# A change to a kernel

A Trainium2 kernel in raw Bass. Each change is traced through the code before it is run; then its result is given, and at the end why.

## The inputs

The reference program's inputs, by name, type and shape:

~~~text
x: float32 [32, 112, 256]
ctx_1024: float32 [32, 375, 256]
L0_attn_W_qkv: float32 [256, 768]
L0_attn_W_out: float32 [256, 256]
L0_xattn_Wq: float32 [256, 256]
L0_xattn_Wkv: float32 [256, 512]
L0_xattn_Wo: float32 [256, 256]
L0_xattn_rel_bias: float32 [32, 16]
L0_ffn_router_w: float32 [8, 256]
L0_ffn_gate_w: float32 [8, 256, 512]
L0_ffn_gate_b: float32 [8, 512]
L0_ffn_up_w: float32 [8, 256, 512]
L0_ffn_up_b: float32 [8, 512]
L0_ffn_down_w: float32 [8, 512, 256]
L0_ffn_down_b: float32 [8, 256]
~~~

## The kernel

This version passes the check below. Parts that the changes do not touch are left out, as marked.

~~~python
from contextlib import ExitStack
import numpy as np
import concourse.bass as bass
from concourse import mybir
F32 = mybir.dt.float32
I32 = mybir.dt.int32
U32 = mybir.dt.uint32
ALU = mybir.AluOpType
ACT = mybir.ActivationFunctionType
AX = mybir.AxisListType
P = 128
H, DH = 16, 16
HG = 4
NG = H // HG
HP = 32
WINDOW = 64
BUCKETS, MAX_EXACT = 32, 8
LARGE = [12, 16, 23, 32, 46, 64, 91]
EPS = 1e-5
MASKED = -1e30
def bucket(rel):
    n = abs(rel)
    return BUCKETS // 2 * (rel > 0) + (n if n < MAX_EXACT else MAX_EXACT + sum(n >= x for x in LARGE))
def constants(S, T, E, NBLK):
    one_hot = np.zeros((BUCKETS, S + T - 1), np.float32)
    for u in range(S + T - 1):
        one_hot[bucket(u - (S - 1)), u] = 1.0
    i, j = np.arange(S)[:, None], np.arange(S)[None, :]
    window = np.where((j <= i) & (j > i - WINDOW), 0.0, MASKED).astype(np.float32)
    head_mask = np.zeros((P, P // DH), np.float32)
    head_mask[np.arange(P), np.arange(P) // DH] = 1.0
    before = (i < j).astype(np.float32)
    return {
        "c_one_hot": one_hot, "c_window": window, "c_head_mask": head_mask, "c_before": before,
        "c_ident": np.eye(P, dtype=np.float32),
        "c_iota": np.broadcast_to(np.arange(max(NBLK, E), dtype=np.float32), (P, max(NBLK, E))).copy(),
        "c_row": np.arange(P, dtype=np.int32)[:, None].copy(),
    }
FRONT = (["xT", "qk", "v"] + [f"{k}{g}" for g in range(NG) for k in ("sc", "pt", "pv")]
         + ["ot", "on", "wo", "x2T", "q2", "c0", "c1", "k0", "k1", "v0", "v1"])
TAIL = ["ot", "on", "wo", "x3T", "rt", "pf"]
FRONT_AT = [["c0"], ["c1", "ln", "xT"], ["k0", "qk"], ["k1", "v"], ["sc0", "v0"], ["sc1", "pt0"], ["sc2", "pv0", "pt1"],
            ["sc3", "pv1", "pt2"], ["pv2", "pt3"], ["v1", "pv3"], ["ot"], ["on"], ["wo"], ["x2T"], ["q2"], []]
TAIL_AT = [["ot"], ["on"], [], ["wo"], [], ["x3T"], ["rt"], [], ["pf"], [], [], [], [], [], [], []]
F_ORDER = [s for steps in FRONT_AT for s in steps if s != "ln"]
N_BANK = {"A": (len(F_ORDER) + 1) // 2, "B": len(F_ORDER) // 2, "T": len(TAIL)}
assert sorted(F_ORDER) == sorted(FRONT)
def place(kind, step):
    if kind == "tail":
        return "T", TAIL.index(step)
    n = F_ORDER.index(step)
    return "AB"[n % 2], n // 2
def decoder_layer(nc, a, out):
    x, ctx = a["x"], a["ctx_1024"]
    B, S, D = x.shape
    T = ctx.shape[1]
    E, _, F = a["L0_ffn_gate_w"].shape
    N = B * S
    DC, FC = D // P, F // P
    TP = 125
    TC = T // TP
    assert T == TC * TP and D == 2 * P and H * DH == D and B % 2 == 0 and S <= P
    NBLK = (2 * N + E * (P - 1)) // P
    NBLK += NBLK % 2
    R = N + P
    XW = D + 2
    SCALE = DH ** -0.5
    xs = nc.dram_tensor("xs", (E * R + P, XW), F32, kind="Internal").ap()
    acc = nc.dram_tensor("acc", (N + P, D), F32, kind="Internal").ap()
    skew = nc.dram_tensor("skew", (S, H, S + T - 1), F32, kind="Internal").ap()
    with ExitStack() as outer:
        def sb(name, shape, dt=F32, stack=None):
            return (stack or outer).enter_context(nc.sbuf_tensor(name, shape, dt))
        def sem(name):
            return outer.enter_context(nc.semaphore(name))
        ident = sb("ident", [P, P])
        gw = sb("gw", [P, E, DC, F])
        uw = sb("uw", [P, E, DC, F])
        blocks = sb("blocks", [P, 2, NBLK], I32)
        iota = sb("iota", [P, max(NBLK, E)])
        pad = sb("pad", [P, XW])
        s_gu = sem("gate_up_loaded")
        s_const = sem("constants_loaded")
        s_blocks = sem("block_table_ready")
        s_pad = sem("padding_written")
        with ExitStack() as st:
            def s1(name, shape, dt=F32):
                return sb(name, shape, dt, st)
# ... lines 89 to 100 left out
            nbias = s1("nbias", [S, H, T])
            rowid = s1("rowid", [P, 1], I32)
            rowf = s1("rowf", [P, 1])
            xin = [s1(f"xin{i}", [S, D]) for i in range(2)]
# ... lines 105 to 129 left out
            NSL = 3
# ... lines 131 to 145 left out
            rst = s1("rst", [S, 1])
            x3 = [[s1(f"x3_{i}{k}", [S, XW]) for k in range(2)] for i in range(2)]
            lg8 = s1("lg8", [S, 8])
            nmx = s1("nmx", [S, 1])
# ... lines 150 to 169 left out
            tbl = sF[0][0:1, :, :].rearrange("p j t -> p (j t)")[:, 0:3 * NBLK].rearrange("p (n b) -> p n b", n=3)
            tails = s1("tails", [1, E], I32)
            bank = {n: st.enter_context(nc.psum_tensor(f"bank_{n}", [P, 512], F32))
                    for n in ("S0", "S1", "P0", "P1", "O", "A", "B", "T")}
# ... lines 174 to 211 left out
            NCONST = 15
            NF, NT = 7, 17
            class Chain:
                def __init__(self, s, per):
                    self.s, self.per, self.k = s, per, {}
                def link(self, eng, b, ins):
                    key = str(b)
                    self.k[key] = self.k.get(key, 0) + 1
                    assert self.k[key] <= self.per
                    ins.then_inc(self.s, 1)
                    eng.wait_ge(self.s, b * self.per + self.k[key])
            def settle(eng, then):
                eng.sem_inc(then, 1)
            def fill_wait(pe, kind, step, b):
                n, k = place(kind, step)
                if not (isinstance(b, int) and b * N_BANK[n] + k == 0):
                    pe.wait_ge(drained[n], b * N_BANK[n] + k)
                return bank[n]
            def filled_wait(eng, kind, step, b):
                n, k = place(kind, step)
                eng.wait_ge(filled[n], b * N_BANK[n] + k + 1)
                return bank[n]
            def drained_wait(eng, kind, step, b):
                n, k = place(kind, step)
                eng.wait_ge(drained[n], b * N_BANK[n] + k + 1)
            def read_out(pe, kind, steps, b, into=None):
                last = {}
                for s in steps:
                    n, k = place(kind, s)
                    last[n] = max(last.get(n, 0), k + 1)
                for n, k in last.items():
                    if into is None or place(kind, into)[0] != n:
                        pe.wait_ge(drained[n], b * N_BANK[n] + k)
            def fill_sem(kind, step):
                return filled[place(kind, step)[0]]
            def drain_sem(kind, step):
                return drained[place(kind, step)[0]]
            def v3(t, n, w, m=P):
                return t[0:m, 0:n * w].rearrange("p (n w) -> p n w", n=n)
            def drive(eng, cross_head, front, tail, cross_end=None):
                def one(c, f, t, pc, fn=None, tn=None):
                    for h in range(H):
                        if c is not None:
                            cross_head(c, h, pc)
                        if t is not None:
                            for s in TAIL_AT[h]:
                                tail(t, s, 1 - pc, t // 2 if tn is None else tn)
                        if f is not None:
                            for s in FRONT_AT[h]:
                                front(f, s, 1 - pc, f // 2 if fn is None else fn)
                    if c is not None and cross_end:
                        cross_end(c, pc)
                one(None, 0, None, 1)
                one(0, 1, None, 0)
                with eng.Fori(0, B // 2 - 1) as m:
                    i = 2 * m + 1
                    one(i, i + 1, i - 1, 1, m + 1, m)
                    one(i + 1, i + 2, i, 0, m + 1, m)
                one(B - 1, None, B - 2, 1)
                one(None, None, B - 1, 0)
            with nc.Block() as block:
                @block.sync
                def _(sp):
                    consts = [
                        (ident[:, :], a["c_ident"]), (window[:, :], a["c_window"]),
                        (hmask[:, :], a["c_head_mask"]), (before[:, :], a["c_before"]),
                        (one_hot[:, :], a["c_one_hot"]), (relb[:, :], a["L0_xattn_rel_bias"]),
# ... lines 279 to 287 left out
                    assert len(consts) == NCONST
                    def load(b, q):
                        sp.dma_start(xin[q][:, :], x[bass.ds(b, 1), :, :].rearrange("o s d -> (o s) d")
                                     if not isinstance(b, int) else x[b]).then_inc(s_x[q], 16)
                        src = ctx[b] if isinstance(b, int) else ctx[bass.ds(b, 1), :, :].rearrange("o t d -> (o t) d")
                        sp.dma_start(cin[q][:, :, :], src.rearrange("(c p) d -> p c d", p=TP)).then_inc(s_c[q], 16)
                    load(0, 0)
                    for dst, src in consts:
                        sp.dma_start(dst, src).then_inc(s_const, 16)
                    load(1, 1)
                    sp.wait_ge(s_fc, 1)
                    sp.dma_start(skew.rearrange("s h u -> h s u"),
# ... lines 300 to 302 left out
                    U = S + T - 1
                    skewed = bass.AP(skew.tensor, S - 1, [[H * U - 1, S], [U, H], [1, T]])
                    sp.dma_start(nbias[:, :, :], skewed).then_inc(s_nb, 16)
                    for e in range(E):
                        sp.dma_start(gw[:, e], a["L0_ffn_gate_w"][e].rearrange("(c p) f -> p c f", p=P)).then_inc(s_gu, 16)
                        sp.dma_start(uw[:, e], a["L0_ffn_up_w"][e].rearrange("(c p) f -> p c f", p=P)).then_inc(s_gu, 16)
                    def reload(b, q):
                        sp.wait_ge(s_x1, b - 1)
                        n, k = place("front", "c1")
                        sp.wait_ge(filled[n], (b - 2) * N_BANK[n] + k + 1)
                        load(b, q)
                    def store(b, q):
                        drained_wait(sp, "tail", "wo", b)
                        dst = acc[bass.ds(b * S, S), :]
                        sp.dma_start(dst, x2[:, :]).then_inc(s_st, 16)
                    reload(2, 0)
                    with sp.Fori(0, B // 2 - 2) as m:
                        i = 2 * m + 1
                        store(i - 1, 0)
                        reload(i + 2, 1)
                        store(i, 1)
                        reload(i + 3, 0)
                    store(B - 4, 0)
                    reload(B - 1, 1)
                    for b in range(B - 3, B):
                        store(b, b % 2)
                    sp.wait_ge(s_tab, 1)
                    for e in range(E):
                        r = sp.value_load(tails[0:1, e:e + 1], min_val=e * R, max_val=e * R + N)
                        sp.dma_start(xs[bass.ds(r, P), :], pad[:, :]).then_inc(s_pad, 16)
                    sp.dma_start(xs[E * R:E * R + P, :], pad[:, :]).then_inc(s_pad, 16)
                    sp.wait_ge(s_pad, 16 * (E + 1))
                    sp.wait_ge(s_st, 16 * B)
                    for q in range(2):
                        sp.wait_ge(s_sc0[q], 16 * B)
                @block.gpsimd
                def _(pool):
                    pool.memset(ones[:, :], 1.0)
                    pool.memset(power[:, :], -0.5)
                    pool.memset(vS[:, :, :], 0.0)
                    pool.memset(v2[0][:, :, :, :], 0.0)
                    pool.memset(v2[1][:, :, :, :], 0.0).then_inc(s_pool, 1)
                    pool.wait_ge(s_pool, 1)
                    pool.memset(vS[:, :, DH:DH + 1], 1.0)
                    pool.memset(v2[0][:, :, :, DH:DH + 1], 1.0)
                    pool.memset(v2[1][:, :, :, DH:DH + 1], 1.0).then_inc(s_pool, 1)
                    def reciprocal_std(r, m2, before, n, before_pow, k, then):
                        pool.wait_ge(before, n)
                        settle(pool, s_gp)
                        pool.tensor_scalar(r[:, :], m2[:, 1:2], EPS, None, ALU.add).then_inc(before_pow, 1)
                        pool.wait_ge(before_pow, k)
                        pool.tensor_tensor(r[:, :], r[:, :], power[:, :], ALU.pow).then_inc(then, 1)
                    def front(b, s, q, n):
                        if s == "ln":
                            reciprocal_std(rstd, mv, s_va, 2 * b + 1, s_pw, 2 * b + 1, s_rs)
                        elif s == "wo":
                            reciprocal_std(rstd, mv, s_va, 2 * b + 2, s_pw, 2 * b + 2, s_rs)
                    def tail(b, s, q, n):
                        if s == "wo":
                            reciprocal_std(rst, mvt, s_vt, b + 1, s_pwt, b + 1, s_rt)
                        elif s == "pf":
                            pool.wait_ge(s_rows, b + 1)
                            settle(pool, s_gp)
                            for k in range(2):
                                pool.indirect_dma_start(
                                    out=xs[:, :], out_offset=bass.IndirectOffsetOnAxis(ap=pos[q][:, k:k + 1], axis=0),
                                    in_=x3[q][k][:, :], in_offset=None).then_inc(s_sc0[q], 16)
                    drive(pool, lambda b, h, q: None, front, tail)
                @block.tensor
                def _(pe):
# ... lines 373 to 376 left out
                    def transposes(dst, src, m, then):
                        for c in range(DC):
                            t = pe.transpose(dst[:, c, :], src[:, c * P:(c + 1) * P], ident[0:m, 0:m])
                        t.then_inc(then, 1)
                    def project(dst, xt, w, cols, n, then):
                        for c in range(DC):
                            m = pe.matmul(dst, xt[:, c, :], w[:, c, cols:cols + n], start=(c == 0), stop=(c == DC - 1))
                        m.then_inc(then, 1)
                    def front(b, s, q, n):
                        if s == "ln":
                            return
                        B_, F_ = fill_wait(pe, "front", s, b), fill_sem("front", s)
# ... lines 389 to 469 left out
                    def scores(b, h, q):
                        k = b * H + h - 1
                        if not (isinstance(k, int) and k <= 0):
                            pe.wait_ge(s_sm, k)
                        if h == 0:
                            read_out(pe, "front", ["q2", "k0", "k1"], b)
                        pe.matmul(bank[f"S{h % 2}"][0:S, 0:T], q2m[q][:, h // 8, h % 8, :], k2T[q][:, h // 8, :],
                                  start=True, stop=True).then_inc(s_sc, 1)
                    def probsT(b, h):
                        k = b * H + h - 1
                        if not (isinstance(k, int) and k <= 0):
                            pe.wait_ge(s_pc, k)
                        pe.wait_ge(s_ex, b * H + h + 1)
                        for t in range(TC):
                            m = pe.transpose(bank[f"P{h % 2}"][0:TP, t * S:(t + 1) * S],
                                             pC[h % NSL][:, t * TP:(t + 1) * TP], ident[0:S, 0:S])
                        m.then_inc(s_tr, 1)
# ... lines 487 to 500 left out
                    def cross_head(b, h, q):
                        scores(b, h, q)
                        if h >= 2:
                            probsT(b, h - 2)
                        if h >= 6 and h % HG == 2:
                            values(b, h // HG - 1, q)
                    def cross_end(b, q):
                        probsT(b, H - 2)
                        probsT(b, H - 1)
                        values(b, NG - 1, q)
                    def tail(b, s, q, n):
                        B_, F_ = fill_wait(pe, "tail", s, b), fill_sem("tail", s)
# ... lines 513 to 535 left out
                def _(act):
                    def copy(dst, src, then):
                        act.activation(dst, src, ACT.Copy).then_inc(then, 1)
                    def front(b, s, q, n):
# ... lines 540 to 546 left out
                        B_, D_ = filled_wait(act, "front", s, b), drain_sem("front", s)
# ... lines 548 to 569 left out
                    def exps(b, h):
                        act.wait_ge(s_sm, b * H + h + 1)
                        k = b * H + h - NSL + 1
                        if not (isinstance(k, int) and k <= 0):
                            act.wait_ge(s_tr, k)
                        act.activation(pC[h % NSL][:, :], sC[h % 2][:, :], ACT.Exp, bias=mC[:, h:h + 1],
                                       scale=-1.0).then_inc(s_ex, 1)
                    def copyT(b, h):
                        act.wait_ge(s_tr, b * H + h + 1)
                        g = h // HG
                        k = b * NG + g - 1
                        if h % HG == 0 and not (isinstance(k, int) and k <= 0):
                            act.wait_ge(s_pv, k)
                        elif h == 0:
                            act.wait_ge(s_skw, 16)
                        copy(pTC[g % 2][:, h % HG, :, :], v3(bank[f"P{h % 2}"], TC, S, TP), s_pc)
                    def cross_head(b, h, q):
                        exps(b, h)
                        if h >= 2:
                            copyT(b, h - 2)
                    def cross_end(b, q):
                        copyT(b, H - 2)
                        copyT(b, H - 1)
                        act.wait_ge(s_pv, (b + 1) * NG)
                        k = b * N_BANK["T"] + 1
                        if not (isinstance(b, int) and b == 0):
                            act.wait_ge(filled["T"], (b - 1) * N_BANK["T"] + 1)
                        copy(oTC[:, :, :], v3(bank["O"], NG, S), drained["O"])
                    def tail(b, s, q, n):
                        if s in ("on", "x3T"):
                            B_, D_ = filled_wait(act, "tail", s, b), drain_sem("tail", s)
                            copy((otT if s == "on" else x3T)[:, :, :], v3(B_, DC, S), D_)
                        elif s == "rt":
                            act.wait_ge(s_lg, b + 1)
                            act.activation(ex[:, :], v3(bank["T"], 1, E, S)[:, 0, :], ACT.Exp, bias=nmx[:, :],
                                           accum_out=zs[:, :]).then_inc(s_er, 1)
                    drive(act, cross_head, front, tail, cross_end)
                @block.vector
                def _(dve):
                    setup = [0]
                    def link0(ins):
                        setup[0] += 1
                        ins.then_inc(s_dc, 1)
                        dve.wait_ge(s_dc, setup[0])
# ... lines 614 to 623 left out
                    dve.wait_ge(s_fb, 1)
                    dve.tensor_scalar(fbias[:, :], bank["O"][0:H, 0:S + T - 1], -1.0, None, ALU.mult).then_inc(s_fc, 1)
                    def layer_norm(chain, b, src, st6, m2, r1, var, rs_, n, outs):
                        chain.link(dve, b, dve.bn_stats(st6[:, :], src))
                        settle(dve, s_gd)
                        dve.bn_aggr(m2[:, :], st6[:, :]).then_inc(var, 1)
                        dve.wait_ge(rs_, n)
                        for o in outs:
                            last = dve.tensor_scalar(o, src, m2[:, 0:1], r1[:, :], ALU.subtract, ALU.mult)
                        return last
                    def masked(dst, src, mask):
                        return dve.tensor_tensor(
                            dst, src.rearrange("p (o s) -> p o s", o=1).to_broadcast([P, P // DH, S]),
                            mask[:, :].rearrange("p (n o) -> p n o", o=1).to_broadcast([P, P // DH, S]), ALU.mult)
                    def normalise(chain, b, B_, r, dst):
                        t = B_[0:S, :].rearrange("p (h w) -> p h w", h=H)
                        chain.link(dve, b, dve.reciprocal(r[:, :], t[:, :, DH]))
                        return dve.tensor_tensor(
                            dst[:, :].rearrange("p (h w) -> p h w", h=H), t[:, :, 0:DH],
                            r[:, :].rearrange("p (h o) -> p h o", o=1).to_broadcast([S, H, DH]), ALU.mult)
                    def front(b, s, q, n):
# ... lines 645 to 647 left out
                        elif s == "qk":
                            B_, D_ = filled_wait(dve, "front", s, b), drain_sem("front", s)
# ... lines 650 to 654 left out
                        elif s[:2] == "sc":
                            g = int(s[2])
                            B_, D_ = filled_wait(dve, "front", s, b), drain_sem("front", s)
# ... lines 658 to 669 left out
                        elif s == "ot":
                            B_, D_ = filled_wait(dve, "front", s, b), drain_sem("front", s)
                            normalise(cf, b, B_, rs, on).then_inc(D_, 1)
                        elif s == "wo":
                            B_, D_ = filled_wait(dve, "front", s, b), drain_sem("front", s)
# ... lines 675 to 679 left out
                        elif s == "q2":
                            B_, D_ = filled_wait(dve, "front", s, b), drain_sem("front", s)
# ... lines 682 to 685 left out
                    def cross_head(b, h, q):
                        dve.wait_ge(s_sc, b * H + h + 1)
                        if isinstance(b, int) and b == 0 and h == 0:
                            dve.wait_ge(s_nb, 16)
                        k = b * H + h - 1
                        if not (isinstance(k, int) and k <= 0):
                            dve.wait_ge(s_ex, k)
                        settle(dve, s_gd)
                        dve.tensor_tensor_reduce(out=sC[h % 2][:, :], in0=bank[f"S{h % 2}"][0:S, 0:T],
                                                 in1=nbias[:, h, :], scale=1.0, scalar=3.0e38, op0=ALU.add, op1=ALU.min,
                                                 accum_out=mC[:, h:h + 1]).then_inc(s_sm, 1)
                    def tail(b, s, q, n):
                        if s in ("on", "x3T"):
                            return
                        B_, D_ = filled_wait(dve, "tail", s, b), drain_sem("tail", s)
                        if s == "ot":
                            normalise(ct, b, B_, rt, otn).then_inc(D_, 1)
                        elif s == "wo":
                            if not (isinstance(b, int) and b == 0):
                                dve.wait_ge(s_st, 16 * b)
                            dve.tensor_tensor(x2[:, :], B_[0:S, 0:D], x1[q][:, :], ALU.add).then_inc(D_, 1)
                            drained_wait(dve, "tail", s, b)
                            if not (isinstance(b, int) and b < 2):
                                dve.wait_ge(s_sc0[q], 32 * n)
                            m = layer_norm(ct, b, x2[:, :], stt, mvt, rst, s_vt, s_rt, b + 1,
                                           [x3[q][k][:, 0:D] for k in range(2)])
                            m.then_inc(s_x3, 1)
                        elif s == "rt":
                            t = B_[0:S, 0:E]
                            settle(dve, s_gd)
                            ct.link(dve, b, dve.max(lg8[:, :], t))
                            dve.tensor_scalar(nmx[:, :], lg8[:, 0:1], -1.0, None, ALU.mult).then_inc(s_lg, 1)
                            dve.wait_ge(s_er, b + 1)
                            ct.link(dve, b, dve.reciprocal(zs[:, :], zs[:, :]))
                            ct.link(dve, b, dve.tensor_scalar(pr[:, :], ex[:, :], zs[:, :], None, ALU.mult))
                            settle(dve, s_gd)
                            ct.link(dve, b, dve.max(top[:, :], pr[:, :]))
# ... lines 723 to 731 left out
                            for k in range(2):
                                dve.tensor_scalar(x3[q][k][:, D:D + 1], top[:, k:k + 1], wsum[:, :], None, ALU.mult)
                            ct.link(dve, b, dve.tensor_scalar(tok[:, :], tok[:, :], float(S), None, ALU.add))
                            for k in range(2):
                                m = dve.tensor_copy(x3[q][k][:, D + 1:D + 2].bitcast(I32), tok[:, :])
                            m.then_inc(D_, 1)
                        elif s == "pf":
                            ct.link(dve, b, dve.tensor_tensor(rank[:, :], B_[0:S, 0:E], run[:, :], ALU.add))
                            for k in range(2):
                                ct.link(dve, b, dve.tensor_tensor_reduce(
                                    out=jk[:, :], in0=oh[:, k, :], in1=rank[:, :], scale=1.0, scalar=0.0,
                                    op0=ALU.mult, op1=ALU.add, accum_out=rk[:, k:k + 1]))
                            ct.link(dve, b, dve.tensor_scalar(posf[:, :], tif[:, :], float(R), None, ALU.mult))
                            ct.link(dve, b, dve.tensor_tensor(posf[:, :], posf[:, :], rk[:, :], ALU.add))
                            dve.tensor_copy(pos[q][:, :], posf[:, :]).then_inc(s_rows, 1)
# ... lines 747 to 758 left out
                    link0(dve.tensor_scalar(nbm[:, 0:1], cum[:, E - 1:E], nb[:, E - 1:E], None, ALU.add))
                    js = iota[0:1, 0:NBLK]
                    link0(dve.memset(tbl[:, :, :], 0.0))
                    for e in range(1, E):
                        link0(dve.tensor_scalar(tbl[:, 2, :], js, cum[:, e:e + 1], None, ALU.is_ge))
                        link0(dve.tensor_tensor(tbl[:, 0, :], tbl[:, 0, :], tbl[:, 2, :], ALU.add))
                        link0(dve.tensor_scalar(tbl[:, 2, :], tbl[:, 2, :], nb[:, e - 1:e], None, ALU.mult))
                        link0(dve.tensor_tensor(tbl[:, 1, :], tbl[:, 1, :], tbl[:, 2, :], ALU.add))
                    link0(dve.tensor_tensor(tbl[:, 1, :], js, tbl[:, 1, :], ALU.subtract))
                    link0(dve.tensor_scalar(tbl[:, 1, :], tbl[:, 1, :], float(P), None, ALU.mult))
                    link0(dve.tensor_scalar(tbl[:, 2, :], tbl[:, 0, :], float(R), None, ALU.mult))
                    link0(dve.tensor_tensor(tbl[:, 1, :], tbl[:, 1, :], tbl[:, 2, :], ALU.add))
                    link0(dve.tensor_scalar(tbl[:, 2, :], js, nbm[:, 0:1], None, ALU.is_lt))
                    link0(dve.tensor_scalar(tbl[:, 1, :], tbl[:, 1, :], float(-E * R), None, ALU.add))
                    link0(dve.tensor_tensor(tbl[:, 1, :], tbl[:, 1, :], tbl[:, 2, :], ALU.mult))
                    link0(dve.tensor_scalar(tbl[:, 1, :], tbl[:, 1, :], float(E * R), None, ALU.add))
                    link0(dve.tensor_scalar(nb[:, :], iota[0:1, 0:E], float(R), None, ALU.mult))
                    link0(dve.tensor_tensor(nb[:, :], nb[:, :], r1, ALU.add))
                    link0(dve.tensor_copy(blocks[0:1, 0, :], tbl[:, 1, :]))
                    link0(dve.tensor_copy(blocks[0:1, 1, :], tbl[:, 0, :]))
                    dve.tensor_copy(tails[:, :], nb[:, :]).then_inc(s_tab, 1)
        with ExitStack() as st:
            def s2(name, shape, dt=F32):
                return sb(name, shape, dt, st)
            dw = s2("dw", [P, E, FC, D])
            gb = s2("gb", [P, E, F])
            ub = s2("ub", [P, E, F])
            db = s2("db", [P, E, D])
            xb = [s2(f"xb{i}", [P, XW]) for i in range(2)]
            xbT = [s2(f"xbT{i}", [P, DC, P]) for i in range(2)]
            g1 = [s2(f"g1_{i}", [P, F]) for i in range(2)]
            g2 = [s2(f"g2_{i}", [P, F]) for i in range(2)]
            u1 = [s2(f"u1_{i}", [P, F]) for i in range(2)]
            hh = [s2(f"hh{i}", [P, F]) for i in range(2)]
            hT = [s2(f"hT{i}", [P, FC, P]) for i in range(2)]
            y1 = [s2(f"y1_{i}", [P, D]) for i in range(2)]
            y2 = [s2(f"y2_{i}", [P, D]) for i in range(2)]
            bankX = st.enter_context(nc.psum_tensor("bankX", [P, 512], F32))
            bankG = [st.enter_context(nc.psum_tensor(f"bankG{i}", [P, 512], F32)) for i in range(2)]
            bankU = [st.enter_context(nc.psum_tensor(f"bankU{i}", [P, 512], F32)) for i in range(2)]
            bankH = st.enter_context(nc.psum_tensor("bankH", [P, 512], F32))
            bankY = [st.enter_context(nc.psum_tensor(f"bankY{i}", [P, 512], F32)) for i in range(2)]
            s_w2 = sem("down_biases_loaded")
            s_xb = [sem("block_loaded0"), sem("block_loaded1")]
            s_bX = sem("block_transposed")
            s_cX = sem("block_copied")
            s_gu2 = sem("gate_up_done")
            s_ga = sem("gate_biased")
            s_ua = sem("up_biased")
            s_si = sem("silu_done")
            s_hh = sem("hidden_ready")
            s_bH = sem("hidden_transposed")
            s_cH = sem("hidden_copied")
            s_y = sem("down_done")
            s_yb = sem("down_biased")
            s_yw = sem("rows_weighted")
            s_add = sem("rows_added")
            s_taken = sem("pool_waits_taken2")
            s_out = sem("output_stored")
            def back(k):
                return isinstance(k, int) and k <= 0
            with nc.Block() as block:
                @block.sync
                def _(sp):
                    sp.dma_start(gb[:, :, :], a["L0_ffn_gate_b"].rearrange("(o e) f -> o e f", o=1).to_broadcast([P, E, F])).then_inc(s_w2, 16)
                    sp.dma_start(ub[:, :, :], a["L0_ffn_up_b"].rearrange("(o e) f -> o e f", o=1).to_broadcast([P, E, F])).then_inc(s_w2, 16)
                    def load(j, q):
                        r = sp.value_load(blocks[0:1, 0, bass.ds(j, 1)], min_val=0, max_val=E * R)
                        sp.dma_start(xb[q][:, :], xs[bass.ds(r, P), :]).then_inc(s_xb[q], 16)
                    load(0, 0)
                    load(1, 1)
                    for e in range(E):
                        sp.dma_start(dw[:, e], a["L0_ffn_down_w"][e].rearrange("(c p) d -> p c d", p=P)).then_inc(s_w2, 16)
                    sp.dma_start(db[:, :, :], a["L0_ffn_down_b"].rearrange("(o e) f -> o e f", o=1).to_broadcast([P, E, D])).then_inc(s_w2, 16)
                    with sp.Fori(0, NBLK // 2 - 1) as m:
                        j = 2 * m + 2
                        sp.wait_ge(s_add, 16 * (j - 1))
                        load(j, 0)
                        sp.wait_ge(s_add, 16 * j)
                        load(j + 1, 1)
                    sp.wait_ge(s_add, 16 * NBLK)
                    NO = 4
                    for n in range(NO):
                        sp.dma_start(out.rearrange("b s d -> (b s) d")[n * N // NO:(n + 1) * N // NO, :],
                                     acc[n * N // NO:(n + 1) * N // NO, :]).then_inc(s_out, 16)
                    sp.wait_ge(s_out, 16 * NO)
                @block.gpsimd
                def _(pool):
                    def hidden(j, q):
                        pool.wait_ge(s_si, j + 1)
                        pool.wait_ge(s_ua, j + 1)
                        if not back(j - 1):
                            pool.wait_ge(s_bH, j - 1)
                        pool.tensor_tensor(hh[q][:, :], g2[q][:, :], u1[q][:, :], ALU.mult).then_inc(s_hh, 1)
                    def add(j, q):
                        pool.wait_ge(s_yw, j + 1)
                        if not back(j):
                            pool.wait_ge(s_add, 16 * j)
                        pool.sem_inc(s_taken, 1)
                        pool.indirect_dma_start(
                            out=acc[:, :], out_offset=bass.IndirectOffsetOnAxis(ap=xb[q][:, D + 1:D + 2].bitcast(I32), axis=0),
                            in_=y2[q][:, :], in_offset=None, compute_op=ALU.add).then_inc(s_add, 16)
                    hidden(0, 0)
                    hidden(1, 1)
                    add(0, 0)
                    with pool.Fori(0, NBLK // 2 - 1) as m:
                        j = 2 * m + 2
                        hidden(j, 0)
                        add(j - 1, 1)
                        hidden(j + 1, 1)
                        add(j, 0)
                    add(NBLK - 1, 1)
                @block.tensor
                def _(pe):
                    def transpose_in(j, q, n):
                        pe.wait_ge(s_xb[q], 16 * (n + 1))
                        if not back(j):
                            pe.wait_ge(s_cX, j)
                        for c in range(DC):
                            m = pe.transpose(bankX[:, c * P:(c + 1) * P], xb[q][:, c * P:(c + 1) * P], ident[:, :])
                        m.then_inc(s_bX, 1)
                    def gate_up(j, q):
                        e = pe.value_load(blocks[0:1, 1, bass.ds(j, 1)], min_val=0, max_val=E - 1)
                        pe.wait_ge(s_cX, j + 1)
                        if not back(j - 1):
                            pe.wait_ge(s_ga, j - 1)
                            pe.wait_ge(s_ua, j - 1)
                        for w, bk in ((gw, bankG[q]), (uw, bankU[q])):
                            for c in range(DC):
                                m = pe.matmul(bk[:, :], xbT[q][:, c, :], w[:, bass.ds(e, 1), c, :].rearrange("p o f -> p (o f)"),
                                              start=(c == 0), stop=(c == DC - 1))
                        m.then_inc(s_gu2, 1)
                        return e
                    def down(j, q):
                        e = pe.value_load(blocks[0:1, 1, bass.ds(j, 1)], min_val=0, max_val=E - 1)
                        pe.wait_ge(s_hh, j + 1)
                        if not back(j):
                            pe.wait_ge(s_cH, j)
                        for c in range(FC):
                            m = pe.transpose(bankH[:, c * P:(c + 1) * P], hh[q][:, c * P:(c + 1) * P], ident[:, :])
                        m.then_inc(s_bH, 1)
                        pe.wait_ge(s_cH, j + 1)
                        if not back(j - 1):
                            pe.wait_ge(s_yb, j - 1)
                        for c in range(FC):
                            m = pe.matmul(bankY[q][:, 0:D], hT[q][:, c, :], dw[:, bass.ds(e, 1), c, :].rearrange("p o f -> p (o f)"),
                                          start=(c == 0), stop=(c == FC - 1))
                        m.then_inc(s_y, 1)
                    pe.wait_ge(s_gu, 16 * 2 * E)
                    transpose_in(0, 0, 0)
                    transpose_in(1, 1, 0)
                    gate_up(0, 0)
                    pe.wait_ge(s_w2, 16 * (E + 3))
                    gate_up(1, 1)
                    down(0, 0)
                    with pe.Fori(0, NBLK // 2 - 1) as m:
                        j = 2 * m + 2
                        transpose_in(j, 0, m + 1)
                        gate_up(j, 0)
                        down(j - 1, 1)
                        transpose_in(j + 1, 1, m + 1)
                        gate_up(j + 1, 1)
                        down(j, 0)
                    down(NBLK - 1, 1)
                @block.scalar
                def _(act):
                    def copy_in(j, q):
                        act.wait_ge(s_bX, j + 1)
                        if not back(j - 1):
                            act.wait_ge(s_gu2, j - 1)
                        act.activation(xbT[q][:, :, :], v3(bankX, DC, P), ACT.Copy).then_inc(s_cX, 1)
                    def silu(j, q):
                        act.wait_ge(s_ga, j + 1)
                        if not back(j - 1):
                            act.wait_ge(s_hh, j - 1)
                        act.activation(g2[q][:, :], g1[q][:, :], ACT.Silu).then_inc(s_si, 1)
                    def copy_h(j, q):
                        act.wait_ge(s_bH, j + 1)
                        if not back(j - 1):
                            act.wait_ge(s_y, j - 1)
                        act.activation(hT[q][:, :, :], v3(bankH, FC, P), ACT.Copy).then_inc(s_cH, 1)
                    copy_in(0, 0)
                    copy_in(1, 1)
                    silu(0, 0)
                    silu(1, 1)
                    copy_h(0, 0)
                    with act.Fori(0, NBLK // 2 - 1) as m:
                        j = 2 * m + 2
                        copy_in(j, 0)
                        copy_h(j - 1, 1)
                        silu(j, 0)
                        copy_in(j + 1, 1)
                        silu(j + 1, 1)
                        copy_h(j, 0)
                    copy_h(NBLK - 1, 1)
                @block.vector
                def _(dve):
                    dve.wait_ge(s_w2, 16 * (E + 3))
                    def bias_gu(j, q):
                        e = dve.value_load(blocks[0:1, 1, bass.ds(j, 1)], min_val=0, max_val=E - 1)
                        dve.wait_ge(s_gu2, j + 1)
                        if not back(j - 1):
                            dve.wait_ge(s_si, j - 1)
                            dve.wait_ge(s_hh, j - 1)
                        dve.tensor_tensor(g1[q][:, :], bankG[q][:, :], gb[:, bass.ds(e, 1), :].rearrange("p o f -> p (o f)"), ALU.add).then_inc(s_ga, 1)
                        dve.tensor_tensor(u1[q][:, :], bankU[q][:, :], ub[:, bass.ds(e, 1), :].rearrange("p o f -> p (o f)"), ALU.add).then_inc(s_ua, 1)
                    def bias_y(j, q):
                        e = dve.value_load(blocks[0:1, 1, bass.ds(j, 1)], min_val=0, max_val=E - 1)
                        dve.wait_ge(s_y, j + 1)
                        dve.tensor_tensor(y1[q][:, :], bankY[q][:, 0:D], db[:, bass.ds(e, 1), :].rearrange("p o f -> p (o f)"), ALU.add).then_inc(s_yb, 1)
                        dve.wait_ge(s_yb, j + 1)
                        if not back(j - 1):
                            dve.wait_ge(s_add, 16 * (j - 1))
                        dve.tensor_scalar(y2[q][:, :], y1[q][:, :], xb[q][:, D:D + 1], None, ALU.mult).then_inc(s_yw, 1)
                    bias_gu(0, 0)
                    bias_gu(1, 1)
                    bias_y(0, 0)
                    with dve.Fori(0, NBLK // 2 - 1) as m:
                        j = 2 * m + 2
                        bias_gu(j, 0)
                        bias_y(j - 1, 1)
                        bias_gu(j + 1, 1)
                        bias_y(j, 0)
                    bias_y(NBLK - 1, 1)
_NAMES = ["x", "ctx_1024", "L0_attn_W_qkv", "L0_attn_W_out", "L0_xattn_Wq", "L0_xattn_Wkv", "L0_xattn_Wo",
          "L0_xattn_rel_bias", "L0_ffn_gate_w", "L0_ffn_gate_b", "L0_ffn_up_w", "L0_ffn_up_b", "L0_ffn_down_w",
          "L0_ffn_down_b"]
def lay_out(inputs):
    arrays = {n: np.ascontiguousarray(inputs[n]) for n in _NAMES}
    B, S, D = arrays["x"].shape
    T = arrays["ctx_1024"].shape[1]
    E = arrays["L0_ffn_gate_w"].shape[0]
    NBLK = (2 * B * S + E * (P - 1)) // P
    arrays.update(constants(S, T, E, NBLK + NBLK % 2))
    arrays["c_router"] = np.ascontiguousarray(np.asarray(inputs["L0_ffn_router_w"]).T)
    return arrays
def kernel(**inputs):
    import concourse.bacc as bacc
    from concourse.bass_utils import run_bass_kernel_spmd
    nc = bacc.Bacc("TRN2", target_bir_lowering=False, num_devices=1)
    arrays = lay_out(inputs)
    aps = {n: nc.dram_tensor(f"in_{n}", v.shape, mybir.dt.from_np(v.dtype), kind="ExternalInput").ap()
           for n, v in arrays.items()}
    out = nc.dram_tensor("out", arrays["x"].shape, F32, kind="ExternalOutput").ap()
    decoder_layer(nc, aps, out)
    r = run_bass_kernel_spmd(nc, [{f"in_{n}": v for n, v in arrays.items()}], core_ids=[0])
    return r.results[0]["out"]
~~~

## The check

Each version is built for the chip and then run in the instruction-level simulator with its race detector on. The run must end, and the outputs must be finite and agree with the reference within bounds. A version can fail by a data race, a semaphore race, a deadlock, NaN or inf, wrong values, a read of memory that it has not written, or a refusal by the build. The simulator fills memory that was never written with NaN and refuses most reads of bytes that still belong to an earlier tile.

## Change 1, to the kernel above

~~~diff
--- before.py
+++ after.py
@@ -61,7 +61,7 @@
     TC = T // TP
     assert T == TC * TP and D == 2 * P and H * DH == D and B % 2 == 0 and S <= P
     NBLK = (2 * N + E * (P - 1)) // P
-    NBLK += NBLK % 2
+    NBLK += -NBLK % 4
     R = N + P
     XW = D + 2
     SCALE = DH ** -0.5
@@ -263,10 +263,12 @@
                         cross_end(c, pc)
                 one(None, 0, None, 1)
                 one(0, 1, None, 0)
-                with eng.Fori(0, B // 2 - 1) as m:
-                    i = 2 * m + 1
-                    one(i, i + 1, i - 1, 1, m + 1, m)
-                    one(i + 1, i + 2, i, 0, m + 1, m)
+                one(1, 2, 0, 1)
+                one(2, 3, 1, 0)
+                with eng.Fori(0, B // 2 - 2) as m:
+                    i = 2 * m + 3
+                    one(i, i + 1, i - 1, 1, m + 2, m + 1)
+                    one(i + 1, i + 2, i, 0, m + 2, m + 1)
                 one(B - 1, None, B - 2, 1)
                 one(None, None, B - 1, 0)
             with nc.Block() as block:
@@ -784,7 +786,7 @@
             gb = s2("gb", [P, E, F])
             ub = s2("ub", [P, E, F])
             db = s2("db", [P, E, D])
-            xb = [s2(f"xb{i}", [P, XW]) for i in range(2)]
+            xb = [s2(f"xb{i}", [P, XW]) for i in range(4)]
             xbT = [s2(f"xbT{i}", [P, DC, P]) for i in range(2)]
             g1 = [s2(f"g1_{i}", [P, F]) for i in range(2)]
             g2 = [s2(f"g2_{i}", [P, F]) for i in range(2)]
@@ -799,7 +801,7 @@
             bankH = st.enter_context(nc.psum_tensor("bankH", [P, 512], F32))
             bankY = [st.enter_context(nc.psum_tensor(f"bankY{i}", [P, 512], F32)) for i in range(2)]
             s_w2 = sem("down_biases_loaded")
-            s_xb = [sem("block_loaded0"), sem("block_loaded1")]
+            s_xb = [sem(f"block_loaded{i}") for i in range(4)]
             s_bX = sem("block_transposed")
             s_cX = sem("block_copied")
             s_gu2 = sem("gate_up_done")
@@ -822,20 +824,19 @@
                 def _(sp):
                     sp.dma_start(gb[:, :, :], a["L0_ffn_gate_b"].rearrange("(o e) f -> o e f", o=1).to_broadcast([P, E, F])).then_inc(s_w2, 16)
                     sp.dma_start(ub[:, :, :], a["L0_ffn_up_b"].rearrange("(o e) f -> o e f", o=1).to_broadcast([P, E, F])).then_inc(s_w2, 16)
-                    def load(j, q):
+                    def load(j, x4):
                         r = sp.value_load(blocks[0:1, 0, bass.ds(j, 1)], min_val=0, max_val=E * R)
-                        sp.dma_start(xb[q][:, :], xs[bass.ds(r, P), :]).then_inc(s_xb[q], 16)
-                    load(0, 0)
-                    load(1, 1)
+                        sp.dma_start(xb[x4][:, :], xs[bass.ds(r, P), :]).then_inc(s_xb[x4], 16)
+                    for j in range(4):
+                        load(j, j)
                     for e in range(E):
                         sp.dma_start(dw[:, e], a["L0_ffn_down_w"][e].rearrange("(c p) d -> p c d", p=P)).then_inc(s_w2, 16)
                     sp.dma_start(db[:, :, :], a["L0_ffn_down_b"].rearrange("(o e) f -> o e f", o=1).to_broadcast([P, E, D])).then_inc(s_w2, 16)
-                    with sp.Fori(0, NBLK // 2 - 1) as m:
-                        j = 2 * m + 2
-                        sp.wait_ge(s_add, 16 * (j - 1))
-                        load(j, 0)
-                        sp.wait_ge(s_add, 16 * j)
-                        load(j + 1, 1)
+                    with sp.Fori(0, NBLK // 4 - 1) as m:
+                        for x4 in range(4):
+                            j = 4 * m + 4 + x4
+                            sp.wait_ge(s_add, 16 * (j - 3))
+                            load(j, x4)
                     sp.wait_ge(s_add, 16 * NBLK)
                     NO = 4
                     for n in range(NO):
@@ -850,32 +851,33 @@
                         if not back(j - 1):
                             pool.wait_ge(s_bH, j - 1)
                         pool.tensor_tensor(hh[q][:, :], g2[q][:, :], u1[q][:, :], ALU.mult).then_inc(s_hh, 1)
-                    def add(j, q):
+                    def add(j, x4):
+                        q = x4 % 2
                         pool.wait_ge(s_yw, j + 1)
                         if not back(j):
                             pool.wait_ge(s_add, 16 * j)
                         pool.sem_inc(s_taken, 1)
                         pool.indirect_dma_start(
-                            out=acc[:, :], out_offset=bass.IndirectOffsetOnAxis(ap=xb[q][:, D + 1:D + 2].bitcast(I32), axis=0),
+                            out=acc[:, :], out_offset=bass.IndirectOffsetOnAxis(ap=xb[x4][:, D + 1:D + 2].bitcast(I32), axis=0),
                             in_=y2[q][:, :], in_offset=None, compute_op=ALU.add).then_inc(s_add, 16)
+                    def step(j, x4):
+                        hidden(j, x4 % 2)
+                        add(j - 1, (x4 - 1) % 4)
                     hidden(0, 0)
-                    hidden(1, 1)
-                    add(0, 0)
-                    with pool.Fori(0, NBLK // 2 - 1) as m:
-                        j = 2 * m + 2
-                        hidden(j, 0)
-                        add(j - 1, 1)
-                        hidden(j + 1, 1)
-                        add(j, 0)
-                    add(NBLK - 1, 1)
+                    for j in range(1, 4):
+                        step(j, j)
+                    with pool.Fori(0, NBLK // 4 - 1) as m:
+                        for x4 in range(4):
+                            step(4 * m + 4 + x4, x4)
+                    add(NBLK - 1, 3)
                 @block.tensor
                 def _(pe):
-                    def transpose_in(j, q, n):
-                        pe.wait_ge(s_xb[q], 16 * (n + 1))
+                    def transpose_in(j, x4, n):
+                        pe.wait_ge(s_xb[x4], 16 * (n + 1))
                         if not back(j):
                             pe.wait_ge(s_cX, j)
                         for c in range(DC):
-                            m = pe.transpose(bankX[:, c * P:(c + 1) * P], xb[q][:, c * P:(c + 1) * P], ident[:, :])
+                            m = pe.transpose(bankX[:, c * P:(c + 1) * P], xb[x4][:, c * P:(c + 1) * P], ident[:, :])
                         m.then_inc(s_bX, 1)
                     def gate_up(j, q):
                         e = pe.value_load(blocks[0:1, 1, bass.ds(j, 1)], min_val=0, max_val=E - 1)
@@ -904,21 +906,23 @@
                             m = pe.matmul(bankY[q][:, 0:D], hT[q][:, c, :], dw[:, bass.ds(e, 1), c, :].rearrange("p o f -> p (o f)"),
                                           start=(c == 0), stop=(c == FC - 1))
                         m.then_inc(s_y, 1)
+                    def step(j, x4, n, last=False):
+                        if not last:
+                            transpose_in(j + 1, (x4 + 1) % 4, n + (x4 + 1) // 4)
+                        gate_up(j, x4 % 2)
+                        down(j - 1, 1 - x4 % 2)
                     pe.wait_ge(s_gu, 16 * 2 * E)
                     transpose_in(0, 0, 0)
                     transpose_in(1, 1, 0)
                     gate_up(0, 0)
                     pe.wait_ge(s_w2, 16 * (E + 3))
-                    gate_up(1, 1)
-                    down(0, 0)
-                    with pe.Fori(0, NBLK // 2 - 1) as m:
-                        j = 2 * m + 2
-                        transpose_in(j, 0, m + 1)
-                        gate_up(j, 0)
-                        down(j - 1, 1)
-                        transpose_in(j + 1, 1, m + 1)
-                        gate_up(j + 1, 1)
-                        down(j, 0)
+                    for j in range(1, 4):
+                        step(j, j, 0)
+                    with pe.Fori(0, NBLK // 4 - 2) as m:
+                        for x4 in range(4):
+                            step(4 * m + 4 + x4, x4, m + 1)
+                    for x4 in range(4):
+                        step(NBLK - 4 + x4, x4, NBLK // 4 - 1, last=x4 == 3)
                     down(NBLK - 1, 1)
                 @block.scalar
                 def _(act):
@@ -937,19 +941,21 @@
                         if not back(j - 1):
                             act.wait_ge(s_y, j - 1)
                         act.activation(hT[q][:, :, :], v3(bankH, FC, P), ACT.Copy).then_inc(s_cH, 1)
+                    def step(j, q, last=False):
+                        if not last:
+                            copy_in(j + 1, 1 - q)
+                        copy_h(j - 1, 1 - q)
+                        silu(j, q)
                     copy_in(0, 0)
                     copy_in(1, 1)
                     silu(0, 0)
-                    silu(1, 1)
-                    copy_h(0, 0)
-                    with act.Fori(0, NBLK // 2 - 1) as m:
-                        j = 2 * m + 2
-                        copy_in(j, 0)
-                        copy_h(j - 1, 1)
-                        silu(j, 0)
-                        copy_in(j + 1, 1)
-                        silu(j + 1, 1)
-                        copy_h(j, 0)
+                    for j in range(1, 4):
+                        step(j, j % 2)
+                    with act.Fori(0, NBLK // 4 - 2) as m:
+                        for x4 in range(4):
+                            step(4 * m + 4 + x4, x4 % 2)
+                    for x4 in range(4):
+                        step(NBLK - 4 + x4, x4 % 2, last=x4 == 3)
                     copy_h(NBLK - 1, 1)
                 @block.vector
                 def _(dve):
@@ -962,24 +968,25 @@
                             dve.wait_ge(s_hh, j - 1)
                         dve.tensor_tensor(g1[q][:, :], bankG[q][:, :], gb[:, bass.ds(e, 1), :].rearrange("p o f -> p (o f)"), ALU.add).then_inc(s_ga, 1)
                         dve.tensor_tensor(u1[q][:, :], bankU[q][:, :], ub[:, bass.ds(e, 1), :].rearrange("p o f -> p (o f)"), ALU.add).then_inc(s_ua, 1)
-                    def bias_y(j, q):
+                    def bias_y(j, x4):
+                        q = x4 % 2
                         e = dve.value_load(blocks[0:1, 1, bass.ds(j, 1)], min_val=0, max_val=E - 1)
                         dve.wait_ge(s_y, j + 1)
                         dve.tensor_tensor(y1[q][:, :], bankY[q][:, 0:D], db[:, bass.ds(e, 1), :].rearrange("p o f -> p (o f)"), ALU.add).then_inc(s_yb, 1)
                         dve.wait_ge(s_yb, j + 1)
                         if not back(j - 1):
                             dve.wait_ge(s_add, 16 * (j - 1))
-                        dve.tensor_scalar(y2[q][:, :], y1[q][:, :], xb[q][:, D:D + 1], None, ALU.mult).then_inc(s_yw, 1)
+                        dve.tensor_scalar(y2[q][:, :], y1[q][:, :], xb[x4][:, D:D + 1], None, ALU.mult).then_inc(s_yw, 1)
+                    def step(j, x4):
+                        bias_gu(j, x4 % 2)
+                        bias_y(j - 1, (x4 - 1) % 4)
                     bias_gu(0, 0)
-                    bias_gu(1, 1)
-                    bias_y(0, 0)
-                    with dve.Fori(0, NBLK // 2 - 1) as m:
-                        j = 2 * m + 2
-                        bias_gu(j, 0)
-                        bias_y(j - 1, 1)
-                        bias_gu(j + 1, 1)
-                        bias_y(j, 0)
-                    bias_y(NBLK - 1, 1)
+                    for j in range(1, 4):
+                        step(j, j)
+                    with dve.Fori(0, NBLK // 4 - 1) as m:
+                        for x4 in range(4):
+                            step(4 * m + 4 + x4, x4)
+                    bias_y(NBLK - 1, 3)
 _NAMES = ["x", "ctx_1024", "L0_attn_W_qkv", "L0_attn_W_out", "L0_xattn_Wq", "L0_xattn_Wkv", "L0_xattn_Wo",
           "L0_xattn_rel_bias", "L0_ffn_gate_w", "L0_ffn_gate_b", "L0_ffn_up_w", "L0_ffn_up_b", "L0_ffn_down_w",
           "L0_ffn_down_b"]
@@ -989,7 +996,7 @@
     T = arrays["ctx_1024"].shape[1]
     E = arrays["L0_ffn_gate_w"].shape[0]
     NBLK = (2 * B * S + E * (P - 1)) // P
-    arrays.update(constants(S, T, E, NBLK + NBLK % 2))
+    arrays.update(constants(S, T, E, NBLK + -NBLK % 4))
     arrays["c_router"] = np.ascontiguousarray(np.asarray(inputs["L0_ffn_router_w"]).T)
     return arrays
 def kernel(**inputs):
~~~

### Trace

1. Hunks, in order.
- `NBLK += -NBLK % 4`: sizes `blocks`, `iota`, `tbl`, and every second-phase trip count.
- `drive`: two trips peeled; `i = 2 * m + 3`, one trip fewer.
- `xb`: two slots become four.
- `s_xb`: two semaphores become four.
- SP: four first loads, then four per trip, waiting `16 * (j - 3)`.
- GpSimd: `add` takes `x4`; `step` is hidden(j), add(j-1).
- TensorE: `transpose_in` takes `x4`; `step` is transpose_in(j+1), gate_up(j), down(j-1); the last four blocks are peeled.
- ScalarE: copy_in(j+1), copy_h(j-1), silu(j); peeled the same way.
- VectorE: `bias_y` takes `x4`; order bias_gu(j), bias_y(j-1).
- `lay_out`: the same rounding for `c_iota`.

2. Rounding. Unary minus binds before `%`, so `-NBLK % 4` is (-NBLK) mod 4: 63 gives 1, hence 64. `lay_out` uses the same formula, so `c_iota` and `iota` have equal widths. What do the extra blocks hold? `tbl[:, 2, :]` is `js < nbm`; where it is 0, row 1 becomes 0 and then `E * R`. SP wrote `pad` there: `xs[E * R:E * R + P, :]`. `tbl[:, 0, :]` counts e from 1 to E-1, so the expert stays at most E-1. `value_load` allows both. `tbl` borrows `3 * NBLK` columns of `sF[0]`, whose shape is left out; it grows by six at most.

3. Peeled `drive`. Old m=0: one(1, 2, 0, 1, 1, 0), one(2, 3, 1, 0, 1, 0). New calls omit fn and tn, so f//2 = 2//2 = 1 and 3//2 = 1; t//2 = 0 and 0. Equal. New loop m=0: i=3, one(3, 4, 2, 1, 2, 1): f//2=2, t//2=1; then one(4, 5, 3, 0, 2, 1): 5//2=2, 3//2=1. Last m = B/2-3: i = B-3, then i+1 = B-2; one(B-1, ...) follows. No block is skipped or repeated.

4. Do integer b values drop a needed wait? VectorE tail `b < 2` skips `s_sc0[q] >= 32 * n`; with n=0 that was a wait for 0. `s_st` is skipped for b=0 only, where it was 0. ScalarE `copyT`: b=1, h=0 has k = 4+0-1 = 3, so `s_pv` is waited. `exps`: b=1, h=0 gives k=14, waited. `fill_wait` skips only for b * N_BANK + k == 0. `Chain` keys are new integers "2", "3" for front and "0", "1" for tail; the end uses B-2 and B-1, distinct from these when B is at least 4, which `store(B - 4, 0)` requires. The chain value is still `b * per + k`. Parts of front and tail are left out, so any integer conditions there are not judged.

5. Slots. Block j sits in slot j mod 4. SP prologue: 0..3. Trip m=0: j=4 waits s_add 16, j=5 waits 32, j=7 waits 64. add(0) raises s_add to 16, so load 4 waits for the last user of slot 0. Is the full 16 from one DMA? `add` waits `16 * j` before issuing the next, so only one add is in flight and no mixed count is possible; the Trainium skill's DMA page warns of exactly such shared counts. Last trip m=NBLK/4-2: j = NBLK-4..NBLK-1, complete.

6. Are the other readers of slot 0 finished at s_add 16? transpose_in(0) precedes s_bX 1, copy_in(0), gate_up(0), and so on to s_y 1; bias_y(0) reads column D before s_yw 1; add(0) waits s_yw 1. All lie behind s_add 16. Does load 4 share s_xb[0] with an unfinished load 0? transpose_in(0) waited 16 first, which is in that chain. VectorE reads `xb[x4]` with no direct s_xb wait, but s_y j+1 follows TensorE's wait for that load.

7. s_xb values on TensorE. transpose_in(0) and (1): n=0, 16. step(1), step(2): slots 2 and 3, 16. step(3, 3, 0): transpose_in(4, 0, 0+1) waits 32, the second load of slot 0. Loop m=0, x4=0: transpose_in(5, 1, 1) waits 32; x4=3: transpose_in(8, 0, 2) waits 48, the third load. Last trip m=NBLK/4-3, x4=3: block NBLK-4, n=NBLK/4-1, wait 16 * NBLK/4, correct. Epilogue: blocks NBLK-3..NBLK-1, none beyond. Steps run 1..3, 4..NBLK-5, NBLK-4..NBLK-1.

8. Can the hoisted transposition hang? TensorE in step 3 needs load 4, which needs add(0). add(0) is GpSimd's step 1, after hidden(1). hidden(1) needs silu(1), in ScalarE's step 1 after copy_in(2) and copy_h(0). copy_in(2) needs transpose_in(2) and s_gu2 >= 1; copy_h(0) needs down(0)'s transposes. All are in TensorE's step 1. bias_y(0) follows bias_gu(1), needing gate_up(1), and down(0), again step 1. Generally, step j needs add(j-3), fed by step j-2. No cycle there.

9. The inner crossing: down(j-1) waits s_cH j in the middle. copy_h(j-1) stands after copy_in(j+1), whose transposition comes first in TensorE's step j and whose s_gu2 j is gate_up(j-1), earlier. down(j-1) also needs hidden(j-1), hence silu(j-1), ScalarE's previous step. silu(j) behind copy_h(j-1) needs bias_gu(j), fed by gate_up(j), which precedes down(j-1). gate_up(j) needs copy_in(j), previous step, and s_ga j-1 from bias_gu(j-2). In the last step, last=True drops transpose_in and copy_in together. s_bX, s_cX and s_gu2 all reach NBLK.

10. Bank and buffer reuse under the new order. bankX: transpose_in(j+1) waits s_cX j+1, copy_in(j) finished. xbT[(j+1)%2]: copy_in(j+1) waits s_gu2 j, gate_up(j-1) finished. bankG, bankU: s_ga and s_ua j-1. bankH: down(j) waits s_cH j. hT: copy_h(j) waits s_y j-1. bankY: s_yb j-1. hh: s_bH j-1. g2: s_hh j-1; y2: `16 * (j - 1)`. Each covers the user two blocks back (one for single banks). VectorE's and GpSimd's sequences are the old ones with other slots, so no reader of y1 or hh moved.

11. Startup and finish. TensorE's s_w2 wait is still before down(0), and SP sends those loads with no wait after its four loads. (x4-1)%4 gives 3 for x4=0, matching block j-1. add(NBLK-1, 3) and bias_y(NBLK-1, 3) match slot 3; down(NBLK-1, 1) has parity 1. SP's output copy waits `16 * NBLK`, so every accumulation has landed.

12. Operands and space. Four xb tiles add 2 x 258 x 4 = 2064 bytes per partition. With F=512, D=256 and E=8 the second phase comes near 168 KiB of about 208, so the growth fits. Engines and memories of the operands do not change. Does the wider unroll exhaust registers? TensorE has eight `value_load`s a trip instead of four, each used briefly; nothing printed shows a limit crossed.

13. Weighing. No fault was met. The riskiest new access is load(j) overwriting `xb[x4]` while TensorE runs a block ahead; `sp.wait_ge(s_add, 16 * (j - 3))` closes it. The remaining doubt is in left-out front and tail lines under integer b, and the width of `sF[0]`. The forecast is a pass.

Verdict before the run: it passes the check (chance of passing: 89 in 100).

### Result

The version passed the check.

## Why change 1 passed

A near version deadlocked:

~~~text
DeadlockException: Deadlock detected!
simulate(): machine quiescent with 5 timeline(s) still parked — deadlock:
  Core 0: PE waits for SP, SP waits for PL, PL waits for ACT, ACT waits for PE.
  The program has branches, so an instruction said to be still to come may never run.
  Core 0: PE is stuck at I-5396 (EventSemaphore, just before kernel.py:884): block_loaded0 (Sem152) is 16 and must be >= 32. SP I-5195 (DMACopy, kernel.py:829) would add 16, but comes 4 instructions after I-5183, where SP is stuck; 1 more instruction would add to it.
[cut]
~~~

From that version to this one (the hunks that bear on the fault; 8 others are left out):

~~~diff
--- before.py
+++ after.py
@@ -787,5 +787,5 @@
             ub = s2("ub", [P, E, F])
             db = s2("db", [P, E, D])
-            xb = [s2(f"xb{i}", [P, XW]) for i in range(2)]
+            xb = [s2(f"xb{i}", [P, XW]) for i in range(4)]
             xbT = [s2(f"xbT{i}", [P, DC, P]) for i in range(2)]
             g1 = [s2(f"g1_{i}", [P, F]) for i in range(2)]
@@ -802,5 +802,5 @@
             bankY = [st.enter_context(nc.psum_tensor(f"bankY{i}", [P, 512], F32)) for i in range(2)]
             s_w2 = sem("down_biases_loaded")
-            s_xb = [sem("block_loaded0"), sem("block_loaded1")]
+            s_xb = [sem(f"block_loaded{i}") for i in range(4)]
             s_bX = sem("block_transposed")
             s_cX = sem("block_copied")
@@ -825,21 +825,17 @@
                     sp.dma_start(gb[:, :, :], a["L0_ffn_gate_b"].rearrange("(o e) f -> o e f", o=1).to_broadcast([P, E, F])).then_inc(s_w2, 16)
                     sp.dma_start(ub[:, :, :], a["L0_ffn_up_b"].rearrange("(o e) f -> o e f", o=1).to_broadcast([P, E, F])).then_inc(s_w2, 16)
-                    def load(j, q):
+                    def load(j, x4):
                         r = sp.value_load(blocks[0:1, 0, bass.ds(j, 1)], min_val=0, max_val=E * R)
-                        sp.dma_start(xb[q][:, :], xs[bass.ds(r, P), :]).then_inc(s_xb[q], 16)
-                    load(0, 0)
-                    load(1, 1)
+                        sp.dma_start(xb[x4][:, :], xs[bass.ds(r, P), :]).then_inc(s_xb[x4], 16)
+                    for j in range(4):
+                        load(j, j)
                     for e in range(E):
                         sp.dma_start(dw[:, e], a["L0_ffn_down_w"][e].rearrange("(c p) d -> p c d", p=P)).then_inc(s_w2, 16)
                     sp.dma_start(db[:, :, :], a["L0_ffn_down_b"].rearrange("(o e) f -> o e f", o=1).to_broadcast([P, E, D])).then_inc(s_w2, 16)
-                    def reload(j, q):
-                        sp.wait_ge(s_add, 16 * (j - 1))
-                        load(j, q)
-                    reload(2, 0)
-                    reload(3, 1)
-                    with sp.Fori(0, NBLK // 2 - 2) as m:
-                        j = 2 * m + 4
-                        reload(j, 0)
-                        reload(j + 1, 1)
+                    with sp.Fori(0, NBLK // 4 - 1) as m:
+                        for x4 in range(4):
+                            j = 4 * m + 4 + x4
+                            sp.wait_ge(s_add, 16 * (j - 3))
+                            load(j, x4)
                     sp.wait_ge(s_add, 16 * NBLK)
                     NO = 4
@@ -862,25 +859,24 @@
                         pool.sem_inc(s_taken, 1)
                         pool.indirect_dma_start(
-                            out=acc[:, :], out_offset=bass.IndirectOffsetOnAxis(ap=xb[q][:, D + 1:D + 2].bitcast(I32), axis=0),
+                            out=acc[:, :], out_offset=bass.IndirectOffsetOnAxis(ap=xb[x4][:, D + 1:D + 2].bitcast(I32), axis=0),
                             in_=y2[q][:, :], in_offset=None, compute_op=ALU.add).then_inc(s_add, 16)
-                    def step(j, q):
-                        hidden(j, q)
-                        add(j - 1, 1 - q)
+                    def step(j, x4):
+                        hidden(j, x4 % 2)
+                        add(j - 1, (x4 - 1) % 4)
                     hidden(0, 0)
                     for j in range(1, 4):
-                        step(j, j % 2)
-                    with pool.Fori(0, NBLK // 2 - 2) as m:
-                        j = 2 * m + 4
-                        step(j, 0)
-                        step(j + 1, 1)
-                    add(NBLK - 1, 1)
+                        step(j, j)
+                    with pool.Fori(0, NBLK // 4 - 1) as m:
+                        for x4 in range(4):
+                            step(4 * m + 4 + x4, x4)
+                    add(NBLK - 1, 3)
                 @block.tensor
                 def _(pe):
-                    def transpose_in(j, q, n):
-                        pe.wait_ge(s_xb[q], 16 * (n + 1))
+                    def transpose_in(j, x4, n):
+                        pe.wait_ge(s_xb[x4], 16 * (n + 1))
                         if not back(j):
                             pe.wait_ge(s_cX, j)
                         for c in range(DC):
-                            m = pe.transpose(bankX[:, c * P:(c + 1) * P], xb[q][:, c * P:(c + 1) * P], ident[:, :])
+                            m = pe.transpose(bankX[:, c * P:(c + 1) * P], xb[x4][:, c * P:(c + 1) * P], ident[:, :])
                         m.then_inc(s_bX, 1)
                     def gate_up(j, q):
@@ -911,9 +907,10 @@
                                           start=(c == 0), stop=(c == FC - 1))
                         m.then_inc(s_y, 1)
+                    def step(j, x4, n, last=False):
+                        if not last:
+                            transpose_in(j + 1, (x4 + 1) % 4, n + (x4 + 1) // 4)
+                        gate_up(j, x4 % 2)
+                        down(j - 1, 1 - x4 % 2)
                     pe.wait_ge(s_gu, 16 * 2 * E)
-                    def step(j, q, n):
-                        transpose_in(j + 1, 1 - q, n)
-                        gate_up(j, q)
-                        down(j - 1, 1 - q)
                     transpose_in(0, 0, 0)
                     transpose_in(1, 1, 0)
~~~

The risk lies in TensorE's `step`, which calls `transpose_in(j + 1, ...)` before `down(j - 1, ...)`.

The near version had that order with two `xb` slots. Its step(1) began with transpose_in(2), waiting for 16 * (1 + 1) = 32 on `block_loaded0`. The message shows this: the semaphore "is 16 and must be >= 32". Load 2 stood behind `sp.wait_ge(s_add, 16 * (j - 1))`, that is 16, from add(0). add(0) needs down(0), which comes later in the same TensorE step. The printed cycle goes through PL and ACT. The part of the message that is printed names no lines there; likely they are hidden(1), waiting for silu(1), and ScalarE's copy_in(2), placed ahead of silu(1) and waiting for the transposition.

Here blocks 0 to 3 load without a wait, into four tiles with four semaphores. Block 4 waits `16 * (j - 3)` = 16. Its transposition is in step(3), while down(0) is in step(1). In general, step j needs add(j-3), whose down(j-3) is in step j-2.

The rule comes from the code: what a queue waits for must not depend on work issued later on that same queue. The unchanged kernel ran down(0) before transpose_in(2).

The trace in hindsight. Step 8 decided it: "TensorE in step 3 needs load 4, which needs add(0)", with everything add(0) needs issued on TensorE by the end of step 1 (`s_gu2` 1, which step 8 also places in step 1, comes from gate_up(0) before it). Steps 5 and 7 support it; recounted, the waits of 16, 32 and 64 on `s_add` and of 16, 32 and 48 on `s_xb` are right. Two side remarks are false, and neither bears on the verdict. Step 1 says "two trips peeled", but `drive` peels one trip, which is two `one` calls. Step 10 says no reader of `hh` moved, but TensorE's down(j-1), which reads it, now stands behind transpose_in(j+1); `s_bH` still guards the reuse.

Step 12's 168 KiB rests on E=8 and, through `blocks` and `iota`, on step 2's NBLK of 64, both of which follow from the printed shapes; with them the printed second-phase and outer tiles sum to 172328 bytes, so the figure holds. Steps 2 and 4 left the width of `sF[0]` and the hidden front and tail lines open; the pass settles both for the checked shapes in the simulator. A chip was not run.

To carry over. When a load's consumer is hoisted ahead of older work on one engine's queue, check that the wait guarding the slot's reuse is met by work issued before the hoisted instruction. The version here does it with four slots, load j waiting for add(j-4).
